# Reworked setup path for the L0 LoRA B matrix: high/low split, a staged SBUF copy, and the order of the setup transposes

A Trainium2 kernel in raw Bass, reviewed for correctness before it was run.

## The reference

~~~python
import numpy as np
import jax
import jax.numpy as jnp
def _softmax(x, axis=-1):
    return jax.nn.softmax(x, axis=axis)
def _gelu(x):
    return jax.nn.gelu(x, approximate=True)
def _silu(x):
    return jax.nn.silu(x)
def _sigmoid(x):
    return jax.nn.sigmoid(x)
def _layernorm(x, axis=-1, eps=1e-05):
    m = jnp.mean(x, axis=axis, keepdims=True)
    v = jnp.var(x, axis=axis, keepdims=True)
    return (x - m) / jnp.sqrt(v + eps)
def _scatter_add(tgt, idx, src, axis=0):
    return tgt.at[idx].add(src)
def _segment_sum(src, seg, n):
    return jax.ops.segment_sum(src, seg, n)
kernel_name = 'mk_adaln_ffn_d2_seqx_r8_6239af'
def setup_inputs(seed: int=0):
    np.random.seed(seed)
    _w = jnp.asarray
    def _rec_inputs():
        import jax
        import jax.numpy as jnp
        _rk = jax.random.key(seed)
        x = -0.000125 + 0.9999 * jax.random.normal(jax.random.fold_in(_rk, 1), (128, 32, 512), jnp.float32)
        _lenS = 32 - jax.random.randint(jax.random.fold_in(_rk, 7), (128,), 0, max(1, 32 // 4) + 1, jnp.int32)
        _lenS2 = 32 - jax.random.randint(jax.random.fold_in(_rk, 8), (128,), 0, max(1, 32 // 4) + 1, jnp.int32)
        cond_128 = 0.0061147 + 1.02565 * jax.random.normal(jax.random.fold_in(_rk, 11), (128, 128), jnp.float32)
        fside_S_0 = -0.022604 + 0.987366 * jax.random.normal(jax.random.fold_in(_rk, 12), (32,), jnp.float32)
        return (x, cond_128, fside_S_0)
    x, cond_128, fside_S_0 = _rec_inputs()
    def _L0_cond_setup():
        import jax, jax.numpy as jnp
        import numpy as np
        K = 8
        T = 1.0
        D_EMBD = 128
        IN_C = 32
        OUT_C = 32
        BS = 32
        H = 512
        HID = 128
        key = jax.random.key(seed)
        ks = jax.random.split(key, 10)
        s = lambda fan_in: 1.0 / np.sqrt(fan_in)
        return {'x': jax.random.normal(ks[0], (BS, IN_C, H), dtype=jnp.float32), 'embedding': jax.random.normal(ks[1], (BS, D_EMBD), dtype=jnp.float32), 'W0': jax.random.normal(ks[2], (D_EMBD, HID), dtype=jnp.float32) * s(D_EMBD), 'b0': jnp.zeros((HID,), dtype=jnp.float32), 'W1': jax.random.normal(ks[3], (HID, HID), dtype=jnp.float32) * s(HID), 'b1': jnp.zeros((HID,), dtype=jnp.float32), 'W2': jax.random.normal(ks[4], (HID, K), dtype=jnp.float32) * s(HID), 'b2': jnp.zeros((K,), dtype=jnp.float32), 'weight': jax.random.normal(ks[5], (K, OUT_C, IN_C, 1), dtype=jnp.float32) * s(IN_C), 'bias_k': jax.random.normal(ks[6], (K, OUT_C), dtype=jnp.float32) * 0.1}
    _L0_cond_all = _L0_cond_setup()
    _L0_cond_in = {k: v for k, v in _L0_cond_all.items() if k in ('W0', 'b0', 'W1', 'b1', 'W2', 'b2', 'weight', 'bias_k')}
    del _L0_cond_all
    def _L0_ffn_setup():
        import jax, jax.numpy as jnp
        import numpy as np
        LORA_R = 16
        SCALE = 16.0 / np.sqrt(16.0)
        NUM_EXPERTS = 4
        TOP_K = 2
        IN_F = 512
        OUT_F = 512
        key = jax.random.key(seed)
        k_x, k_a, k_b, k_r = jax.random.split(key, 4)
        x = jax.random.normal(k_x, (2, 256, IN_F), dtype=jnp.float32)
        A = jax.random.normal(k_a, (NUM_EXPERTS, LORA_R, IN_F), dtype=jnp.float32) * (1.0 / np.sqrt(IN_F))
        B = jax.random.normal(k_b, (NUM_EXPERTS, OUT_F, LORA_R), dtype=jnp.float32) * 0.02
        Wr = jax.random.normal(k_r, (NUM_EXPERTS, IN_F), dtype=jnp.float32) * 0.02
        return {'x': x, 'A': A, 'B': B, 'Wr': Wr}
    _L0_ffn_all = _L0_ffn_setup()
    _L0_ffn_in = {k: v for k, v in _L0_ffn_all.items() if k in ('A', 'B', 'Wr')}
    del _L0_ffn_all
    def _L1_cond_setup():
        import jax, jax.numpy as jnp
        import numpy as np
        from jax import lax
        N, C_IN, L = (32, 32, 512)
        C_OUT, K, GROUPS = (32, 9, 4)
        C_DIM, PAD, STRIDE = (128, 4, 1)
        key = jax.random.key(seed)
        k1, k2, k3, k4, k5 = jax.random.split(key, 5)
        x = jax.random.normal(k1, (N, C_IN, L), dtype=jnp.float32)
        c = jax.random.normal(k2, (N, C_DIM), dtype=jnp.float32)
        weight = jax.random.normal(k3, (C_OUT, C_IN // GROUPS, K), dtype=jnp.float32)
        c_weight = jax.random.normal(k4, (C_OUT, C_DIM), dtype=jnp.float32)
        bias = jax.random.normal(k5, (C_OUT,), dtype=jnp.float32)
        return {'x': x, 'c': c, 'weight': weight, 'c_weight': c_weight, 'bias': bias}
    _L1_cond_all = _L1_cond_setup()
    _L1_cond_in = {k: v for k, v in _L1_cond_all.items() if k in ('weight', 'c_weight')}
    del _L1_cond_all
    def _L1_ffn_setup():
        import jax, jax.numpy as jnp
        import numpy as np
        B, S, IN, OUT = (4, 256, 512, 512)
        E, K, R = (8, 2, 16)
        CAP_FACTOR = 3.0
        ALPHA = 1.0 / R
        LN_EPS = 1e-05
        key = jax.random.key(seed)
        ks = jax.random.split(key, 6)
        return {'x': jax.random.normal(ks[0], (B, S, IN), dtype=jnp.float32), 'weight': jax.random.normal(ks[1], (OUT, IN), dtype=jnp.float32) * 0.02, 'lora_A': jax.random.normal(ks[2], (E, IN, R), dtype=jnp.float32) / np.sqrt(R), 'lora_B': jax.random.normal(ks[3], (E, R, OUT), dtype=jnp.float32) * 0.02, 'gw1': jax.random.normal(ks[4], (4 * E, IN), dtype=jnp.float32) * 0.02, 'gb1': jnp.zeros((4 * E,), dtype=jnp.float32), 'ln_gamma': jnp.ones((4 * E,), dtype=jnp.float32), 'ln_beta': jnp.zeros((4 * E,), dtype=jnp.float32), 'gw2': jax.random.normal(ks[5], (E, 4 * E), dtype=jnp.float32) * 0.02, 'gb2': jnp.zeros((E,), dtype=jnp.float32)}
    _L1_ffn_all = _L1_ffn_setup()
    _L1_ffn_in = {k: v for k, v in _L1_ffn_all.items() if k in ('weight', 'lora_A', 'lora_B', 'gw1', 'gb1', 'ln_gamma', 'ln_beta', 'gw2', 'gb2')}
    del _L1_ffn_all
    return {'x': x, 'cond_128': cond_128, 'fside_S_0': fside_S_0, 'L0_cond_W0': _L0_cond_in['W0'], 'L0_cond_b0': _L0_cond_in['b0'], 'L0_cond_W1': _L0_cond_in['W1'], 'L0_cond_b1': _L0_cond_in['b1'], 'L0_cond_W2': _L0_cond_in['W2'], 'L0_cond_b2': _L0_cond_in['b2'], 'L0_cond_weight': _L0_cond_in['weight'], 'L0_cond_bias_k': _L0_cond_in['bias_k'], 'L0_ffn_A': _L0_ffn_in['A'], 'L0_ffn_B': _L0_ffn_in['B'], 'L0_ffn_Wr': _L0_ffn_in['Wr'], 'L1_cond_weight': _L1_cond_in['weight'], 'L1_cond_c_weight': _L1_cond_in['c_weight'], 'L1_ffn_weight': _L1_ffn_in['weight'], 'L1_ffn_lora_A': _L1_ffn_in['lora_A'], 'L1_ffn_lora_B': _L1_ffn_in['lora_B'], 'L1_ffn_gw1': _L1_ffn_in['gw1'], 'L1_ffn_gb1': _L1_ffn_in['gb1'], 'L1_ffn_ln_gamma': _L1_ffn_in['ln_gamma'], 'L1_ffn_ln_beta': _L1_ffn_in['ln_beta'], 'L1_ffn_gw2': _L1_ffn_in['gw2'], 'L1_ffn_gb2': _L1_ffn_in['gb2']}
def reference(x, cond_128, fside_S_0, L0_cond_W0, L0_cond_b0, L0_cond_W1, L0_cond_b1, L0_cond_W2, L0_cond_b2, L0_cond_weight, L0_cond_bias_k, L0_ffn_A, L0_ffn_B, L0_ffn_Wr, L1_cond_weight, L1_cond_c_weight, L1_ffn_weight, L1_ffn_lora_A, L1_ffn_lora_B, L1_ffn_gw1, L1_ffn_gb1, L1_ffn_ln_gamma, L1_ffn_ln_beta, L1_ffn_gw2, L1_ffn_gb2):
    import jax
    import jax.numpy as jnp
    def _L0_cond_ref(x, embedding, W0, b0, W1, b1, W2, b2, weight, bias_k):
        import jax, jax.numpy as jnp
        import numpy as np
        K = 8
        T = 1.0
        D_EMBD = 128
        IN_C = 32
        OUT_C = 32
        BS = 32
        H = 512
        HID = 128
        h = jax.nn.gelu(embedding @ W0 + b0, approximate=False)
        h = jax.nn.gelu(h @ W1 + b1, approximate=False)
        att = jax.nn.softmax((h @ W2 + b2) / T, axis=-1)
        agg_w = jnp.einsum('bk,koi->boi', att, weight[..., 0])
        agg_b = att @ bias_k
        out = jnp.einsum('boi,bih->boh', agg_w, x) + agg_b[:, :, None]
        return out
    def _L0_ffn_ref(x, A, B, Wr):
        import jax, jax.numpy as jnp
        import numpy as np
        LORA_R = 16
        SCALE = 16.0 / np.sqrt(16.0)
        NUM_EXPERTS = 4
        TOP_K = 2
        IN_F = 512
        OUT_F = 512
        orig_shape = x.shape
        flat = x.reshape(-1, orig_shape[-1])
        logits = flat @ Wr.T
        topk_vals, topk_idx = jax.lax.top_k(logits, TOP_K)
        T = flat.shape[0]
        neg_inf = jnp.finfo(logits.dtype).min
        sparse = jnp.full_like(logits, neg_inf)
        rows = jnp.arange(T)[:, None]
        sparse = sparse.at[rows, topk_idx].set(topk_vals)
        gates = jax.nn.softmax(sparse, axis=-1)
        mid = jnp.einsum('tf,erf->ter', flat, A)
        all_deltas = jnp.einsum('ter,eor->teo', mid, B) * SCALE
        delta = jnp.sum(gates[:, :, None] * all_deltas, axis=1)
        return delta.reshape(*orig_shape[:-1], -1)
    def _L1_cond_ref(x, c, weight, c_weight, bias):
        import jax, jax.numpy as jnp
        import numpy as np
        from jax import lax
        N, C_IN, L = (32, 32, 512)
        C_OUT, K, GROUPS = (32, 9, 4)
        C_DIM, PAD, STRIDE = (128, 4, 1)
        out = lax.conv_general_dilated(x, weight, window_strides=(STRIDE,), padding=[(PAD, PAD)], dimension_numbers=('NCH', 'OIH', 'NCH'), feature_group_count=GROUPS)
        ctx = jnp.einsum('nd,od->no', c, c_weight)
        out = out + ctx[:, :, None] + bias[None, :, None]
        return out
    def _L1_ffn_ref(x, weight, lora_A, lora_B, gw1, gb1, ln_gamma, ln_beta, gw2, gb2):
        import jax, jax.numpy as jnp
        import numpy as np
        B, S, IN, OUT = (4, 256, 512, 512)
        E, K, R = (8, 2, 16)
        CAP_FACTOR = 3.0
        ALPHA = 1.0 / R
        LN_EPS = 1e-05
        orig_shape = x.shape
        xf = x.reshape(-1, orig_shape[-1])
        N = xf.shape[0]
        capacity = int(CAP_FACTOR * N / E)
        h = xf @ gw1.T + gb1
        mu = jnp.mean(h, axis=-1, keepdims=True)
        var = jnp.mean((h - mu) ** 2, axis=-1, keepdims=True)
        h = (h - mu) * jax.lax.rsqrt(var + LN_EPS) * ln_gamma + ln_beta
        h = jax.nn.relu(h)
        gates = h @ gw2.T + gb2
        top_v, top_i = jax.lax.top_k(gates, K)
        top_g = jax.nn.softmax(top_v, axis=-1)
        onehot = (top_i[..., None] == jnp.arange(E)).astype(xf.dtype)
        counts = onehot.sum(axis=0)
        allowed = (counts <= capacity).astype(xf.dtype)
        w = jnp.einsum('nke,nk,ke->ne', onehot, top_g, allowed)
        main = xf @ weight.T
        tmp = jnp.einsum('ni,eir->enr', xf, lora_A)
        tmp = tmp * w.T[:, :, None]
        lora = jnp.einsum('enr,ero->no', tmp, lora_B) * ALPHA
        out = main + lora
        return out.reshape(*orig_shape[:-1], weight.shape[0])
    x = x + _L0_ffn_ref(_L0_cond_ref(x, cond_128, L0_cond_W0, L0_cond_b0, L0_cond_W1, L0_cond_b1, L0_cond_W2, L0_cond_b2, L0_cond_weight, L0_cond_bias_k), L0_ffn_A, L0_ffn_B, L0_ffn_Wr)
    x = x + _L1_ffn_ref(_L1_cond_ref(x, cond_128, L1_cond_weight, L1_cond_c_weight, fside_S_0), L1_ffn_weight, L1_ffn_lora_A, L1_ffn_lora_B, L1_ffn_gw1, L1_ffn_gb1, L1_ffn_ln_gamma, L1_ffn_ln_beta, L1_ffn_gw2, L1_ffn_gb2)
    return x
_drawn_inputs = setup_inputs
def setup_inputs(seed=0):
    import zlib
    import numpy as np
    out = dict(_drawn_inputs(seed))
    spreads = {'L0_cond_b0': (0.0, 0.8),
     'L0_cond_b1': (0.0, 0.572),
     'L0_cond_b2': (0.0, 0.675),
     'L1_ffn_gb1': (0.0, 2.0),
     'L1_ffn_ln_gamma': (1.0, 0.6),
     'L1_ffn_ln_beta': (0.0, 1.643),
     'L1_ffn_gb2': (0.0, 0.1)}
    factors = {'L0_cond_bias_k': 5.209}
    for name, (base, spread) in spreads.items():
        noise = np.random.default_rng([zlib.crc32(name.encode()), seed]).standard_normal(out[name].shape)
        drawn = base * np.exp(spread * noise) if base else spread * noise
        out[name] = jnp.asarray(drawn.astype(out[name].dtype))
    for name, factor in factors.items():
        out[name] = (out[name] * factor).astype(out[name].dtype)
    return out
~~~

## The kernel before

This version passed the check below.

Parts that the change does not touch are left out, as marked.

~~~python
import concourse.bass as bass
from concourse import mybir
from contextlib import ExitStack
def adaln_ffn_kernel(nc: bass.Bass, x, cond, fside, w0, b0, w1, b1, w2, b2, mixw, mixb, ffa, ffb, ffr,
                     convw, ctxw, wmain, lora_a, lora_b, gw1, gb1, gamma, beta, gw2, gb2, out):
    fp32 = mybir.dt.float32
    fp32r = mybir.dt.float32r
    ALU = mybir.AluOpType
    ACT = mybir.ActivationFunctionType
    AXX = mybir.AxisListType.X
    P = 128
    NB, C, H = x.shape
    K0 = mixw.shape[0]
    E0, R0 = ffa.shape[0], ffa.shape[1]
    ER0 = E0 * R0
    UC = ER0 + E0
    SCALE0 = 16.0 / float(R0) ** 0.5
    E1, R1 = lora_a.shape[0], lora_a.shape[2]
    ER1 = E1 * R1
    G1 = gw1.shape[0]
    GC = G1 + ER1
    GB = G1 // R1
    MC = (H + GC) // 2
    TAPS = convw.shape[2]
    CG = convw.shape[1]
    CAPACITY = int(3.0 * NB * C / E1)
    ALPHA = 1.0 / R1
    EPS = 1e-05
    BT = P // C
    NT = 4
    NS = NB // (BT * NT)
    Q = 4
    M = H // Q
    HC = H // P
    G = C // CG
    KC = 3 * C
    NTAP = 16
    ST = NT * H
# ... lines 39 to 41 left out
    with ctx:
        def sb(name, shape, dt=fp32):
            return ctx.enter_context(nc.sbuf_tensor(name, shape, dt))
        def sem(name):
            return ctx.enter_context(nc.semaphore(name))
# ... lines 47 to 113 left out
        def early(parts, shape):
# ... lines 115 to 123 left out
            return a.rearrange(f"p ({' '.join(names)}) -> p {' '.join(names)}",
                               **{k: d for k, d in zip(names[1:], shape[1:])})
        wn = early(P, [HC, H])
        wk = early(P, [C // 4, C])
        wkr = early(P, [C // 4, BT, C])
        bn = early(P, [HC, ER0])
        bn2 = early(P, [HC, 2, ER0])
        aw = early(UC, [H])
        gw1n = early(G1, [H])
        gw2n = early(E1, [NT, G1])
        condn = early(P, [P])
        w0n = early(P, [P])
        w1n = early(P, [P])
        condT = early(P, [P])
        h1 = early(P, [P])
        h2 = early(P, [P])
        w2n = early(P, [K0])
        b0c = early(P, [1])
        b1c = early(P, [1])
        b2b = early(P, [K0])
        mbn = early(K0, [BT, C])
        ctxn = early(C, [P])
        ctxT = early(P, [C])
        bex = early(P, [G * Q * CG])
        fsb = early(P, [C])
        taps = early(C, [C, NTAP])
        att = early(P, [K0])
        atte = early(P, [K0])
        attw = early(P, [4, C])
        attT = early(P, [P])
        attD = early(P, [4, NT * BT])
        sm = early(P, [4])
        pmsum = early(P, [UC])
        def pb(name):
            return ctx.enter_context(nc.psum_tensor(name, [P, 512], fp32))
        ps_a = [pb("ps_a0"), pb("ps_a1")]
        ps_t = pb("ps_t")
        ps_v = pb("ps_v")
        ps_d = [pb("ps_d0"), pb("ps_d1")]
        ps_c = pb("ps_c")
        ps_g = pb("ps_g")
        x1d = nc.dram_tensor("x1d", (NS * NT, P, H), fp32).ap()
        s_x = [sem(f"x_loaded{i}") for i in range(2)]
        s_xf, s_xh, s_x1st = sem("x_first_half_loaded"), sem("x_second_half_loaded"), sem("x_second_step_loaded")
        s_ld = {n: sem(f"ld_{n}") for n in ("cond", "w0", "w1", "w2", "b0", "b1", "b2", "side", "aw", "mixw", "mixb",
                                            "bn", "w", "gate", "ctx", "conv", "lora", "lora_a", "rows", "norm")}
        s_id = sem("ident_steps")
        s_const = sem("consts_ready")
        s_zero = sem("zeros_ready")
        s_wk0 = sem("mix_zeros_ready")
        names = ("condT", "pm", "h1", "ctxT", "b", "h2", "gw1", "att", "ctx", "rs", "attT", "wkr", "bias", "pmsum")
        s_sp = {n: sem(f"setup_ps_{n}") for n in names}
        s_ss = {n: sem(f"setup_sb_{n}") for n in names}
        s_wps, s_whi, s_wlo = sem("w_ps"), sem("w_hi"), sem("w_lo")
        s_mps, s_msa, s_msd = sem("mix_ps"), sem("mix_copied_act"), sem("mix_copied_dve")
        s_mp0 = sem("first_mix_ps")
        s_mbps, s_mbsb = sem("mixbias_ps"), sem("mixbias_sb")
        s_cw, s_bn = sem("convw_ready"), sem("b_doubled")
        s_lbh, s_lb = sem("lora_b_hi"), sem("lora_b_split")
        s_gah, s_gal = sem("ga_hi"), sem("ga_lo")
        s_sd = sem("setup_chain")
        s_attd, s_atte = sem("att_shifted"), sem("att_exp")
        s_attD = sem("att_on_strips")
        s_xtp, s_xt = sem("xT_ps"), sem("xT_copied")
        s_up, s_u = sem("u_ps"), sem("u_copied")
        s_bd, s_vb = sem("mixbd_ready"), sem("vbias_ready")
        s_vp, s_v = sem("v_ps"), sem("v_ready")
        s_df0, s_ex0 = sem("gate0_shifted"), sem("gate0_exp")
        s_c0 = sem("gate0_chain")
        s_gm, s_gtp, s_gt = sem("gm_ready"), sem("gmT_ps"), sem("gmT_copied")
        s_dp, s_x1 = sem("delta_ps"), sem("x1_ready")
        s_x1q0 = [sem(f"first_x1_reordered{t}") for t in range(NT)]
        s_x1q = sem("x1_reordered")
        s_x1w = [sem(f"x1_in_dram_{n}") for n in ("0", "1", "2_3")]
        s_xg = [sem(f"xg_loaded{i}") for i in range(2)]
# ... lines 199 to 221 left out
        o1h_last = [wt_hi[:, :, H:H + P], gmT[:, :].rearrange("p (q m) -> p q m", q=Q)]
        o1l_last = [wt_lo[:, :, H:H + P], b_lo[:, :].rearrange("p (q m) -> p q m", q=Q)]
        ps_last = [ps_d[0], ps_d[1], ps_t, ps_d[0]]
        xs_early = [y_all[:, (NS - 2 + i) * ST:(NS - 1 + i) * ST].rearrange("p (t h) -> p t h", t=NT)
                    for i in range(2)]
        xq0 = [xq[:, 0], xq[:, 1]] + [oT[:, i].rearrange("p b m -> p (b m)").rearrange("p (q m) -> p q m", q=Q)
                                      for i in range(2)]
        lb_hi, lb_lo = b_hi, gms[:, :, :, :].rearrange("p t a c -> p (t a c)")
        yo = [[xT[:, t, :, :].rearrange("p c m -> p (c m)") for t in range(NT)],
              [xg[:, :, :, :, :].rearrange("p i b g m -> p (i b g m)")[:, t * H:(t + 1) * H] for t in range(NT)]]
# ... lines 232 to 234 left out
        MO = C // 4
# ... lines 236 to 269 left out
        def _(sp):
            sp.dma_start(condn, cond).then_inc(s_ld["cond"], 16)
            sp.dma_start(w0n, w0).then_inc(s_ld["w0"], 16)
            sp.dma_start(w1n, w1).then_inc(s_ld["w1"], 16)
            sp.dma_start(ctxn, ctxw).then_inc(s_ld["ctx"], 16)
            sp.dma_start(w2n, w2).then_inc(s_ld["w2"], 16)
            sp.dma_start(aw[0:ER0], ffa.rearrange("e r h -> (e r) h")).then_inc(s_ld["aw"], 16)
# ... lines 277 to 283 left out
            for e in range(E0):
                sp.dma_start(bn[:, :, e * R0:(e + 1) * R0],
                             ffb[e].rearrange("(p c) r -> p c r", c=HC)).then_inc(s_ld["bn"], 16)
            sp.dma_start(xs_early[1], x_v[1]).then_inc(s_x1st, 16)
            sp.dma_start(wn, wmain.rearrange("(c p) h -> p c h", p=P)).then_inc(s_ld["w"], 16)
            sp.dma_start(gw1n, gw1).then_inc(s_ld["gate"], 16)
            sp.dma_start(gw2n, row(gw2, 1, NT)).then_inc(s_ld["gate"], 16)
            sp.dma_start(xs[0][:, :, :], x_v[2]).then_inc(s_x[0], 16)
# ... lines 292 to 365 left out
        def _(pool):
# ... lines 367 to 402 left out
            def bias_mixed(u):
                wait(pool, s_v, u)
                pool.tensor_tensor(vb[:, :, :], row(mixbias[:, bass.ds(u * NT, NT)], 2, UC),
                                   row(rs[:, :], 1, NT), ALU.mult).then_inc(s_vb, 1)
            def rstd(u):
                pool.wait_ge(s_var, u + 1)
                pool.tensor_tensor(small[:, 16, :], small[:, 15, :], mhalf[:, :], ALU.pow).then_inc(s_rstd, 1)
            pool.wait_ge(s_ld["mixw"], 64)
            pool.tensor_copy(wkr, row(wk, 2, BT)).then_inc(s_ss["wkr"], 1)
            pool.wait_ge(s_ld["bn"], 16 * E0)
            pool.tensor_copy(bn2, row(bn, 2, 2)).then_inc(s_bn, 1)
            for d, src in ((gb1_b, gb1), (gb2_b, gb2)):
                pool.dma_start(d[:, :], src.partition_broadcast(P)).then_inc(s_ld["rows"], 16)
            pool.wait_ge(s_const, 4)
            pool.wait_ge(s_mbsb, 1)
            pool.wait_ge(s_ss["rs"], 1)
            bias_mixed(0)
            for d, src in ((gammaT, gamma), (betaT, beta)):
# ... lines 421 to 423 left out
            def o1_low(u, t):
# ... lines 425 to 427 left out
                if at_step(u, NS - 1) and t >= 2:
                    hi, lo = o1h_last[t - 2], o1l_last[t - 2]
                pool.tensor_tensor(lo, o1[t % 2][:, :, :], hi.bitcast(fp32), ALU.subtract).then_inc(s_o1l, 1)
            def step(s, par, k):
                if at_step(s, -1):
# ... lines 433 to 439 left out
                    pool.tensor_tensor(blocks(wt_lo[:, :, H:H + GC]), ga[:, :, :, :],
                                       blocks(wt_hi[:, :, H:H + GC].bitcast(fp32)), ALU.subtract).then_inc(s_gal, 1)
                    o1_low(0, 0)
                    return
# ... lines 444 to 454 left out
                if at_step(s, NS - 2):
                    pool.wait_ge(s_lbh, 1)
                    pool.wait_ge(s_gtp, NS)
                    pool.tensor_tensor(lb_lo, lbn, lb_hi[:, :].bitcast(fp32), ALU.subtract).then_inc(s_lb, 1)
            steps(pool, step, -1, NS - 1)
            def weigh(u, buffer):
# ... lines 461 to 466 left out
            def split(s, par, k):
                if has(s, 2):
                    weigh(s + 2, par)
                if has(s, 0) and has(s, 1):
                    pool.wait_ge(s_lth, s + 2)
                    wait(pool, s_lp, s * NT)
                    pool.tensor_tensor(lt_lo[1 - par][:, :], lt[1 - par][:, :], lt_hi[1 - par][:, :].bitcast(fp32),
                                       ALU.subtract).then_inc(s_ltl, 1)
            steps(pool, split, -1, NS - 1)
        @block.scalar
        def _(act):
# ... lines 478 to 483 left out
            def x_transposed(u, tiles=range(NT)):
                for t in tiles:
                    act.wait_ge(s_xtp, u * NT + t + 1)
                    if t == 0:
                        wait(act, s_up, u)
                    nc.scalar.activation(xT[:, t, :, :].rearrange("p c m -> p (c m)"), ps_a[t % 2][:, :],
                                         ACT.Copy).then_inc(s_xt, 1)
            def u_out(u):
                act.wait_ge(s_up, u + 1)
                wait(act, s_vp, u)
                nc.scalar.activation(u_sb[:, :, :].rearrange("p t c -> p (t c)"), ps_a[0][:, 0:NT * UC],
                                     ACT.Copy).then_inc(s_u, 1)
            def gate0_exp(u):
                act.wait_ge(s_df0, u + 1)
                nc.scalar.activation(sc0[:, 1, :, :], sc0[:, 0, :, :], ACT.Exp).then_inc(s_ex0, 1)
            act.wait_ge(s_sp["h1"], 1)
            act.wait_ge(s_ld["b0"], 16)
            nc.scalar.activation(h1, ps_t[:, 0:P], ACT.Gelu, bias=b0c).then_inc(s_ss["h1"], 1)
            act.wait_ge(s_sp["h2"], 1)
            act.wait_ge(s_ld["b1"], 16)
            nc.scalar.activation(h2, ps_t[:, 0:P], ACT.Gelu, bias=b1c).then_inc(s_ss["h2"], 1)
            act.wait_ge(s_attd, 1)
            nc.scalar.activation(atte, att, ACT.Exp).then_inc(s_atte, 1)
            x_transposed(0)
            u_out(0)
            act.wait_ge(s_sp["bias"], 1)
            nc.scalar.activation(biasT[:, :], ps_t[:, 0:NB], ACT.Copy).then_inc(s_ss["bias"], 1)
            def mix_copied(part, j):
                act.wait_ge(s_mps, part)
                nc.scalar.activation(mix_home(part, j), mix_part(j), ACT.Copy).then_inc(s_msa, 1)
            gate0_exp(0)
            x_transposed(1, (0, 1))
            mix_copied(1, 2)
            mix_copied(1, 3)
            x_transposed(1, (2, 3))
            mix_copied(1, 0)
            mix_copied(1, 1)
            def w_hi(q):
                act.wait_ge(s_wps, q + 1)
                nc.scalar.activation(wt_hi[:, q, 0:H], ps_w[q][:, :], ACT.Copy).then_inc(s_whi, 1)
            def x1_reorder(u, t):
                act.wait_ge(s_x1, u * NT + t + 1)
                if at_step(u, 1) and t < 2:
                    act.wait_ge(s_x1w[t], 16)
                elif t >= 2 and not at_step(u, 0):
                    act.wait_ge(s_x1w[t - 2], (u + 1) * 16)
                elif t == 0:
                    wait(act, s_x1w[2], u * 32)
                dst, done = (xq0[t], s_x1q0[t]) if at_step(u, 0) else (xq[:, t % 2], s_x1q)
                nc.scalar.activation(dst, y_all[:, bass.ds(u * ST + t * H, H)].rearrange("p (m q) -> p q m", q=Q),
                                     ACT.Copy).then_inc(done, 1)
            def o_in(t):
                return ps_t[:, :].rearrange("p (b q o) -> p q b o", q=Q, o=CG)
            def o_hi(u, t):
                act.wait_ge(s_tp, u * NT + t + 1)
                wait(act, s_mp, u * NT + t - 1)
                nc.scalar.activation(o1h[t % 2][:, :, :].rearrange("p q (b o) -> p q b o", o=CG), o_in(t),
                                     ACT.Copy).then_inc(s_o1h, 1)
                nc.scalar.activation(o1[t % 2][:, :, :].rearrange("p q (b o) -> p q b o", o=CG), o_in(t),
                                     ACT.Copy).then_inc(s_o1, 1)
            def step(s, par, k):
                def ga_out(t):
# ... lines 546 to 551 left out
                    if t == 0:
                        wait(act, s_hsr, s)
                    nc.scalar.activation(hs[:, t, :], ps_g[:, at:at + G1], ACT.Copy)
                    nc.scalar.activation(tmp_all[:, bass.ds((s * NT + t) * ER1, ER1)], ps_g[:, at + G1:at + GC],
                                         ACT.Copy).then_inc(s_g, 1)
                def gm_out(u):
                    act.wait_ge(s_gtp, u + 1)
                    wait(act, s_dp, u * NT)
                    nc.scalar.activation(gmT[:, :], ps_t[:, :], ACT.Copy).then_inc(s_gt, 1)
                def gate1_exp():
                    act.wait_ge(s_df1, s)
                    nc.scalar.activation(sc1[:, 2, :, :], sc1[:, 1, :, :], ACT.Exp).then_inc(s_ex1, 1)
                def hidden_out():
                    act.wait_ge(s_htp, s)
                    wait(act, s_rp, s - 1)
                    bank = ps_a[s - (NS - 1)] if at_step(s, NS - 1) or at_step(s, NS) else ps_t
                    nc.scalar.activation(hT[:, :], bank[:, 0:P], ACT.Relu, bias=betaT[:, :], scale=gammaT[:, :])\
                        .then_inc(s_ht, 1)
                def o_plain(t):
# ... lines 571 to 573 left out
                    nc.scalar.activation(o1[t % 2][:, :, :].rearrange("p q (b o) -> p q b o", o=CG), o_in(t),
                                         ACT.Copy).then_inc(s_o1, 1)
                def o_hi_later(t):
                    act.wait_ge(s_o1, s * NT + t + 1)
                    nc.scalar.activation(o1h_last[t - 2], o1[t % 2][:, :, :], ACT.Copy).then_inc(s_o1h, 1)
                if at_step(s, -1):
                    gm_out(0)
# ... lines 581 to 591 left out
                    gate0_exp(1)
                    act.wait_ge(s_ss["gw1"], 1)
                    act.wait_ge(s_ld["lora_a"], 16)
                    nc.scalar.activation(blocks(wt_hi[:, :, H:H + GC]), ga[:, :, :, :], ACT.Copy).then_inc(s_gah, 1)
                    gm_out(1)
                    u_out(2)
# ... lines 598 to 647 left out
                if at_step(s, NS - 2):
                    act.wait_ge(s_ld["lora"], 16)
                    nc.scalar.activation(lb_hi[:, :], lbn, ACT.Copy).then_inc(s_lbh, 1)
                ga_out(3)
            steps(act, step, -1, NS)
            def split(s, par, k):
                if has(s, 1):
                    act.wait_ge(s_ltp, s + 2)
                    wait(act, s_lp, s * NT)
                    wait(act, s_ltl, s - 1)
                    last = nc.scalar.activation(lt_hi[1 - par][:, :], ps_a[1 - par][:, :], ACT.Copy)
                    if has(s, 0):
                        last = nc.scalar.activation(lt[1 - par][:, :], ps_a[1 - par][:, :], ACT.Copy)
                    last.then_inc(s_lth, 1)
            steps(act, split, -1, NS - 1)
        @block.vector
        def _(dve):
            link, n = chain(dve, s_sd, 0)
            V = nc.vector
            def gates0(u):
# ... lines 668 to 674 left out
                link(V.reduce_max(small[:, 0, :], lg, AXX))
                V.tensor_tensor(sc0[:, 0, :, :], lg, row(small[:, 0, :], 2, E0), ALU.subtract).then_inc(s_df0, 1)
                link(V.tensor_tensor(pair0[:, 0], row(lg, 2, E0), row(lg, 3, E0), ALU.is_gt))
                link(V.tensor_tensor(pair0[:, 1], pair0[:, 0], row(upper[:, 0:E0, 0:E0], 1, NT), ALU.mult))
                link(V.reduce_sum(sc0[:, 2], pair0[:, 1], AXX))
                link(V.reduce_sum(sc0[:, 3], pair0[:, 1].rearrange("p t e j -> p t j e"), AXX))
                link(V.tensor_tensor(sc0[:, 4], sc0[:, 2], sc0[:, 3], ALU.subtract))
                link(V.tensor_tensor(sc0[:, 5], sc0[:, 4], row(sel0[:, :], 1, NT), ALU.is_lt))
                dve.wait_ge(s_ex0, u + 1)
# ... lines 684 to 693 left out
                V.tensor_tensor(gms[:, :, 1, :], gm[:, :, :], gms[:, :, 0, :].bitcast(fp32),
                                ALU.subtract).then_inc(s_gm, 1)
                assert n[0] == N_C0, n[0]
            V.memset(wk, 0.0)
            V.memset(attw, 0.0).then_inc(s_wk0, 1)
            dve.wait_ge(s_sp["condT"], 1)
            V.tensor_copy(condT, ps_c[:, 0:P]).then_inc(s_ss["condT"], 1)
            dve.wait_ge(s_sp["ctxT"], 1)
            V.tensor_copy(ctxT, ps_g[:, 0:C]).then_inc(s_ss["ctxT"], 1)
            dve.wait_ge(s_sp["att"], 1)
            dve.wait_ge(s_ld["b2"], 16)
            link(V.tensor_tensor(att, ps_t[:, 0:K0], b2b, ALU.add))
            link(V.reduce_max(sm[:, 0:1], att, AXX))
            V.tensor_scalar(att, att, sm[:, 0:1], None, ALU.subtract).then_inc(s_attd, 1)
            dve.wait_ge(s_wk0, 1)
            dve.wait_ge(s_atte, 1)
            link(V.reduce_sum(sm[:, 1:2], atte, AXX))
            link(V.reciprocal(sm[:, 2:3], sm[:, 1:2]))
            V.tensor_scalar(attw[:, :, 0:K0], row(atte, 1, 4), sm[:, 2:3], None, ALU.mult).then_inc(s_ss["att"], 1)
            dve.wait_ge(s_sp["pm"], 1)
            V.tensor_copy(pm[:, :, :].rearrange("p c u -> p (c u)"), ps_t[:, 0:HC * UC]).then_inc(s_ss["pm"], 1)
            dve.wait_ge(s_sp["ctx"], 1)
            dve.wait_ge(s_ld["side"], 16)
            V.tensor_tensor(bex.rearrange("n (g q o) -> n g q o", q=Q, o=CG),
                            row(ps_g[:, 0:C].rearrange("n (g o) -> n g o", o=CG), 2, Q),
                            row(fsb.rearrange("n (g o) -> n g o", o=CG), 2, Q), ALU.add).then_inc(s_ss["ctx"], 1)
            dve.wait_ge(s_sp["attT"], 1)
            dve.wait_ge(s_const, 4)
            V.tensor_tensor(attD, row(ps_v[:, 0:N0], 1, 4), row(repmask[:, :], 2, N0), ALU.mult).then_inc(s_attD, 1)
            V.tensor_copy(attT, ps_v[:, 0:P]).then_inc(s_ss["attT"], 1)
            dve.wait_ge(s_ss["pm"], 1)
            V.reduce_sum(pmsum, pm[:, :, :].rearrange("p c u -> p u c"), AXX).then_inc(s_ss["pmsum"], 1)
            dve.wait_ge(s_sp["b"], 1)
            b_in = ps_t[:, :].rearrange("p (c m) -> p c m", c=HC)
            link(V.tensor_copy(b_hi[:, :].rearrange("p (m c) -> p c m", c=HC), b_in))
            V.tensor_tensor(b_lo[:, :].rearrange("p (m c) -> p c m", c=HC), b_in,
                            b_hi[:, :].bitcast(fp32).rearrange("p (m c) -> p c m", c=HC),
                            ALU.subtract).then_inc(s_ss["b"], 1)
            dve.wait_ge(s_mp0, 1)
            V.tensor_tensor(mixbd[:, :, :, :], ps_c[:, :].rearrange("p (o t r) -> p t r o", t=NT, r=BT),
                            row(row(repmask[:, :], 1, NT), 3, C), ALU.mult).then_inc(s_bd, 1)
            dve.wait_ge(s_mbps, 1)
            for r in range(BT):
                last = V.tensor_copy(mixbias[C * r:C * r + C, :],
                                     ps_v[C * r:C * r + C, 128:128 + NB].rearrange("p (n r) -> p n r", r=BT)[:, :, r])
            last.then_inc(s_mbsb, 1)
            V.tensor_copy(rs[:, :], ps_v[:, RS0:RS0 + UC]).then_inc(s_ss["rs"], 1)
            gates0(0)
            dve.wait_ge(s_ld["rows"], 16 * 2)
            def y_out(u, t):
                if at_step(u, NS - 1):
                    dve.wait_ge(s_mp, u * NT + t + 1)
                    yt = y_all[:, bass.ds(u * ST + t * H, H)]
                    V.tensor_tensor(yt, ps_last[t][:, :], yt, ALU.add).then_inc(s_y, 1)
                else:
                    dve.wait_ge(s_ma, u * NT + t + 1)
                    yt = y_all[:, bass.ds(u * ST + t * H, MC)]
                    V.tensor_tensor(yt, ps_d[t % 2][:, 0:MC], yt, ALU.add)
                    dve.wait_ge(s_mp, u * NT + t + 1)
                    yt = y_all[:, bass.ds(u * ST + t * H + MC, H - MC)]
                    V.tensor_tensor(yt, ps_g[:, 0:H - MC], yt, ALU.add).then_inc(s_y, 1)
            def w_lo(q):
                dve.wait_ge(s_whi, q + 1)
                V.tensor_tensor(wt_lo[:, q, 0:H], ps_w[q][:, :], wt_hi[:, q, 0:H].bitcast(fp32),
                                ALU.subtract).then_inc(s_wlo, 1)
            def choices_first(u):
                link, n = chain(dve, s_c2, u * N_C2)
                dve.wait_ge(s_rp, u + 1)
                V.tensor_tensor(sc1[:, 0], ps_v[:, 0:NT * E1].rearrange("p (t e) -> p t e", t=NT),
                                row(gb2_b[:, :], 1, NT), ALU.add).then_inc(s_r, 1)
                dve.wait_ge(s_r, u + 1)
                link(V.tensor_tensor(pair1[:, :, :, :], row(sc1[:, 0], 2, E1), row(sc1[:, 0], 3, E1), ALU.is_gt), False)
                link(V.reduce_max(small[:, 4, :], sc1[:, 0], AXX))
                link(V.tensor_tensor(pair1[:, :, :, :], pair1[:, :, :, :], row(upper[:, :, :], 1, NT), ALU.mult), False)
                V.tensor_tensor(sc1[:, 1], sc1[:, 0], row(small[:, 4, :], 2, E1), ALU.subtract).then_inc(s_df1, 1)
                dve.wait_ge(s_c2, u * N_C2 + n[0])
                link(V.reduce_sum(sc1[:, 3], pair1[:, :, :, :], AXX), False)
                link(V.reduce_sum(sc1[:, 4], pair1[:, :, :, :].rearrange("p t e j -> p t j e"), AXX))
                assert n[0] == N_C2A, n[0]
            def choices_counted(u, between=None):
                link, n = chain(dve, s_c2, u * N_C2 + N_C2A)
                link(V.tensor_tensor(sc1[:, 5], sc1[:, 3], sc1[:, 4], ALU.subtract))
                chosen = V.tensor_tensor(oh[:, :, :, :], row(sc1[:, 5], 2, 2), row(sel1[:, :, :], 1, NT), ALU.is_equal)
                if at_step(u, NS - 1):
# ... lines 778 to 819 left out
            def step(s, par, k):
# ... lines 821 to 824 left out
                if at_step(s, -1):
                    for t in range(NT):
                        x1_out(0, t, xs_early[0])
                    dve.wait_ge(s_sp["gw1"], 1)
                    dve.wait_ge(s_zero, 2)
                    for t in range(NT):
                        V.tensor_copy(gw2bd[G1 * t:G1 * t + G1, t, :],
                                      ps_v[G1 * t:G1 * t + G1, Q * G1:Q * G1 + E1])
                    V.tensor_copy(ga[:, 0:GB, :, :], ps_v[:, 0:Q * G1].rearrange("p (q e r) -> p e q r", q=Q, r=R1))\
                     .then_inc(s_ss["gw1"], 1)
                    for j in (1, 3):
                        dve.wait_ge(s_mps, 2)
# ... lines 837 to 845 left out
                    gates0(1)
                    dve.wait_ge(s_ss["bias"], 1)
                    dve.wait_ge(s_x1w[2], 32)
                    o_out(0, 0)
# ... lines 850 to 931 left out
        def _(pe):
            T = nc.tensor
# ... lines 934 to 959 left out
            def main(u, t, phases=range(Q)):
# ... lines 961 to 989 left out
                if phases[-1] == Q - 1:
                    last.then_inc(s_mp, 1)
            def keep_busy(n, bank=ps_d[0]):
                for _ in range(n):
                    T.matmul(bank[:, 0:2 * P], ones[:, :], row(ones[:, :], 1, 2), start=True, stop=True)
            pe.wait_ge(s_id, 2)
            keep_busy(2)
            pe.wait_ge(s_const, 1)
            pe.wait_ge(s_ld["cond"], 16)
            T.transpose(ps_c[:, 0:P], condn, idp).then_inc(s_sp["condT"], 1)
            keep_busy(1)
            pe.wait_ge(s_ld["w0"], 16)
            pe.wait_ge(s_ss["condT"], 1)
            T.matmul(ps_t[:, 0:P], w0n, condT, start=True, stop=True).then_inc(s_sp["h1"], 1)
            keep_busy(1)
            pe.wait_ge(s_ld["ctx"], 16)
            T.transpose(ps_g[:, 0:C], ctxn, ident[0:C, 0:C]).then_inc(s_sp["ctxT"], 1)
            pe.wait_ge(s_ld["w1"], 16)
            pe.wait_ge(s_ss["h1"], 1)
            T.matmul(ps_t[:, 0:P], w1n, h1, start=True, stop=True).then_inc(s_sp["h2"], 1)
            keep_busy(1)
            pe.wait_ge(s_ss["ctxT"], 1)
            T.matmul(ps_g[:, 0:C], condT, ctxT, start=True, stop=True).then_inc(s_sp["ctx"], 1)
            keep_busy(1)
            pe.wait_ge(s_ld["w2"], 16)
            pe.wait_ge(s_ss["h2"], 1)
            T.matmul(ps_t[:, 0:K0], h2, w2n, start=True, stop=True).then_inc(s_sp["att"], 1)
            keep_busy(1)
            pe.wait_ge(s_xf, 16)
            t1(0, xs_early[0], 0)
            t1(0, xs_early[0], 1)
            pe.wait_ge(s_ld["aw"], 32)
            pe.wait_ge(s_attd, 1)
            for c in range(HC):
                last = T.transpose(ps_t[:, c * UC:(c + 1) * UC], aw[:, c * P:(c + 1) * P], ident[0:UC, 0:UC])
            last.then_inc(s_sp["pm"], 1)
            pe.wait_ge(s_ss["att"], 1)
            T.transpose(ps_v[:, 0:P], attw.rearrange("p j k -> p (j k)"), idp).then_inc(s_sp["attT"], 1)
            pe.wait_ge(s_xh, 16)
            pe.wait_ge(s_xt, 1)
            t1(0, xs_early[0], 2)
            pe.wait_ge(s_xt, 2)
            t1(0, xs_early[0], 3)
            pe.wait_ge(s_ss["pm"], 1)
            u_products(0, (0, 1))
            pe.wait_ge(s_bn, 1)
            for c in range(HC):
                last = T.transpose(ps_t[:, c * P:(c + 1) * P], bn2[:, c, :, :].rearrange("p d e -> p (d e)"), idp)
            last.then_inc(s_sp["b"], 1)
            pe.wait_ge(s_attD, 1)
            pe.wait_ge(s_ss["wkr"], 1)
            for o in range(MO):
                last = T.matmul(ps_c[:, o * 4 * N0:(o + 1) * 4 * N0],
                                wkr[:, o, :, :].rearrange("k r i -> k (r i)"),
                                attD.rearrange("p j n -> p (j n)"), start=True, stop=True)
            last.then_inc(s_mp0, 1)
            pe.wait_ge(s_ld["mixb"], 16)
            pe.wait_ge(s_ss["attT"], 1)
            T.matmul(ps_v[:, P:P + NB], mbn.rearrange("k r o -> k (r o)"), attT[0:K0], start=True, stop=True)
            pe.wait_ge(s_ss["pmsum"], 1)
            T.matmul(ps_v[:, RS0:RS0 + UC], ones[:, :], pmsum, start=True, stop=True).then_inc(s_mbps, 1)
            u_products(0, (2, 3))
            pe.wait_ge(s_bd, 1)
            keep_busy(1)
            pe.wait_ge(s_mbsb, 1)
            pe.wait_ge(s_ss["rs"], 1)
            mix(0)
            pe.wait_ge(s_ss["b"], 1)
            T.transpose(ps_t[:, 0:NB], bex, idp).then_inc(s_sp["bias"], 1)
            def mixture(part):
                for o in range(4):
                    for j in range(4):
                        last = T.matmul(ps_m[j][:, o * (NB - N0):(o + 1) * (NB - N0)],
                                        wkr[C * j:C * (j + 1), 4 * part - 4 + o, :, :].rearrange("k r i -> k (r i)"),
                                        attT[C * j:C * (j + 1), N0:NB], start=True, stop=True)
                last.then_inc(s_mps, 1)
            pe.wait_ge(s_x1st, 16)
            pe.wait_ge(s_xt, NT)
            t1(1, xs_early[1], 0)
            t1(1, xs_early[1], 1)
            pe.wait_ge(s_ss["ctx"], 1)
            mixture(1)
            for t in (2, 3):
                pe.wait_ge(s_xt, NT + t - 1)
                t1(1, xs_early[1], t)
            pe.wait_ge(s_ld["gate"], 32)
            pe.wait_ge(s_v, 1)
            for q in range(Q):
                last = T.transpose(ps_v[:, q * G1:(q + 1) * G1],
                                   gw1n.rearrange("p (m q) -> p q m", q=Q)[:, q, :], ident[0:G1, 0:G1])
            T.transpose(ps_v[:, Q * G1:Q * G1 + E1], gw2n.rearrange("e t c -> e (t c)"),
                        ident[0:E1, 0:E1]).then_inc(s_sp["gw1"], 1)
            def w_transposed(q):
                if q == 0:
# ... lines 1084 to 1089 left out
                else:
                    pe.wait_ge(s_msd, 2)
                for c in range(HC):
                    last = T.transpose(ps_w[q][:, c * P:(c + 1) * P], wn[:, c, :].rearrange("p (m q) -> p q m", q=Q)[:, q, :], idp)
                last.then_inc(s_wps, 1)
            u_products(1, (0,))
# ... lines 1096 to 1102 left out
            def o_transposed(u, t):
# ... lines 1104 to 1112 left out
                for b in range(BT):
                    last = T.transpose(ps_t[:, b * P:(b + 1) * P],
                                       oT[:, t % 2, b, :], idp)
                last.then_inc(s_tp, 1)
            def step(s, par, k):
# ... lines 1118 to 1125 left out
                def delta(u, t):
# ... lines 1127 to 1131 left out
                    lhs = gmT[:, t * P:(t + 1) * P]
                    T.matmul(ps_d[t % 2][:, :], lhs, b_hi[:, :], start=True, stop=False)
                    T.matmul(ps_d[t % 2][:, :], lhs, b_lo[:, :], start=False, stop=True).then_inc(s_dp, 1)
                def x_transposed(t):
                    if t == 0:
# ... lines 1137 to 1140 left out
                def gm_transposed(u):
# ... lines 1142 to 1144 left out
                    elif at_step(u, 0):
                        pe.wait_ge(s_ss["bias"], 1)
                    for t in range(NT):
                        last = T.transpose(ps_t[:, t * P:(t + 1) * P],
                                           gms[:, t, :, :].bitcast(fp32).rearrange("p a c -> p (a c)"), idp)
                    last.then_inc(s_gtp, 1)
                def hidden_transposed():
                    pe.wait_ge(s_h, s)
                    bank = ps_t
                    if at_step(s, NS - 1) or at_step(s, NS):
                        bank = ps_a[s - (NS - 1)]
                    else:
                        pe.wait_ge(s_o1, s * NT + 3)
                    T.transpose(bank[:, 0:P], hr[:, :, :].rearrange("p t g -> p (t g)"), idp).then_inc(s_htp, 1)
                def router():
                    pe.wait_ge(s_ht, s)
                    pe.wait_ge(s_v, upto(s + 3, NS))
                    T.matmul(ps_v[:, 0:NT * E1], hT[:, :], gw2bd[:, :, :].rearrange("p t e -> p (t e)"),
                             start=True, stop=True).then_inc(s_rp, 1)
                if at_step(s, -1):
                    gm_transposed(0)
                    u_products(1, (1,))
                    pe.wait_ge(s_gt, 1)
                    pe.wait_ge(s_msa, 4)
                    delta(0, 0)
                    delta(0, 1)
                    u_products(1, (2,))
                    delta(0, 2)
                    delta(0, 3)
                    u_products(1, (3,))
                    pe.wait_ge(s_x1, NT)
                    mixture(2)
                    def x_third(t):
                        pe.wait_ge(s_xt, 2 * NT + max(t - 1, 0))
                        t1(2, xs[0], t)
                    pe.wait_ge(s_x[0], 16)
                    pe.wait_ge(s_u, 2)
                    x_third(0)
                    x_third(1)
                    w_transposed(0)
                    w_transposed(1)
                    x_third(2)
                    x_third(3)
                    pe.wait_ge(s_ss["gw1"], 1)
                    mix(1)
                    w_transposed(2)
                    w_transposed(3)
                    u_products(2, (0, 1))
                    pe.wait_ge(s_cw, 1)
# ... lines 1194 to 1328 left out
_INS = ['x', 'cond_128', 'fside_S_0', 'L0_cond_W0', 'L0_cond_b0', 'L0_cond_W1', 'L0_cond_b1', 'L0_cond_W2',
# ... lines 1330 to 1332 left out
def kernel(**inputs):
# ... lines 1334 to 1339 left out
    for name in _INS:
        a = _np.ascontiguousarray(inputs[name])
        arrays[f"in_{name}_dram"] = a
        args.append(nc.dram_tensor(f"in_{name}_dram", a.shape, _mybir.dt.from_np(a.dtype), kind="ExternalInput").ap())
    shape = _np.shape(inputs['x'])
    args.append(nc.dram_tensor("out_dram", shape, _mybir.dt.float32, kind="ExternalOutput").ap())
# ... lines 1346 to 1349 left out
~~~

## The change

The change takes the B transposes and their high/low split out of the chain that leads to the first mix. PE now transposes B into `ps_t` after the first mixture and U products. DVE rounds it to `b_hi`, and ACT stages an unrounded copy, `b_plain`, in SBUF. The subtraction that makes `b_lo` can then run after the first gates, reading SBUF only, and `ps_t` is freed for the bias transpose before it. PE waits for the finished split only before the first `delta`.

~~~diff
--- before.py
+++ after.py
@@ -153,8 +153,9 @@
         attT = early(P, [P])
         attD = early(P, [4, NT * BT])
         sm = early(P, [4])
         pmsum = early(P, [UC])
+        b_plain = early(P, [HC, P])
         def pb(name):
             return ctx.enter_context(nc.psum_tensor(name, [P, 512], fp32))
         ps_a = [pb("ps_a0"), pb("ps_a1")]
         ps_t = pb("ps_t")
@@ -170,9 +171,9 @@
         s_id = sem("ident_steps")
         s_const = sem("consts_ready")
         s_zero = sem("zeros_ready")
         s_wk0 = sem("mix_zeros_ready")
-        names = ("condT", "pm", "h1", "ctxT", "b", "h2", "gw1", "att", "ctx", "rs", "attT", "wkr", "bias", "pmsum")
+        names = ("condT", "pm", "h1", "ctxT", "b", "h2", "gw1", "att", "ctx", "rs", "attT", "wkr", "bias", "pmsum", "b_hi", "b_plain")
         s_sp = {n: sem(f"setup_ps_{n}") for n in names}
         s_ss = {n: sem(f"setup_sb_{n}") for n in names}
         s_wps, s_whi, s_wlo = sem("w_ps"), sem("w_hi"), sem("w_lo")
         s_mps, s_msa, s_msd = sem("mix_ps"), sem("mix_copied_act"), sem("mix_copied_dve")
@@ -505,8 +506,10 @@
             act.wait_ge(s_attd, 1)
             nc.scalar.activation(atte, att, ACT.Exp).then_inc(s_atte, 1)
             x_transposed(0)
             u_out(0)
+            act.wait_ge(s_sp["b"], 1)
+            nc.scalar.activation(b_plain.rearrange("p c m -> p (c m)"), ps_t[:, :], ACT.Copy).then_inc(s_ss["b_plain"], 1)
             act.wait_ge(s_sp["bias"], 1)
             nc.scalar.activation(biasT[:, :], ps_t[:, 0:NB], ACT.Copy).then_inc(s_ss["bias"], 1)
             def mix_copied(part, j):
                 act.wait_ge(s_mps, part)
@@ -722,14 +725,8 @@
             V.tensor_tensor(attD, row(ps_v[:, 0:N0], 1, 4), row(repmask[:, :], 2, N0), ALU.mult).then_inc(s_attD, 1)
             V.tensor_copy(attT, ps_v[:, 0:P]).then_inc(s_ss["attT"], 1)
             dve.wait_ge(s_ss["pm"], 1)
             V.reduce_sum(pmsum, pm[:, :, :].rearrange("p c u -> p u c"), AXX).then_inc(s_ss["pmsum"], 1)
-            dve.wait_ge(s_sp["b"], 1)
-            b_in = ps_t[:, :].rearrange("p (c m) -> p c m", c=HC)
-            link(V.tensor_copy(b_hi[:, :].rearrange("p (m c) -> p c m", c=HC), b_in))
-            V.tensor_tensor(b_lo[:, :].rearrange("p (m c) -> p c m", c=HC), b_in,
-                            b_hi[:, :].bitcast(fp32).rearrange("p (m c) -> p c m", c=HC),
-                            ALU.subtract).then_inc(s_ss["b"], 1)
             dve.wait_ge(s_mp0, 1)
             V.tensor_tensor(mixbd[:, :, :, :], ps_c[:, :].rearrange("p (o t r) -> p t r o", t=NT, r=BT),
                             row(row(repmask[:, :], 1, NT), 3, C), ALU.mult).then_inc(s_bd, 1)
             dve.wait_ge(s_mbps, 1)
@@ -737,9 +734,17 @@
                 last = V.tensor_copy(mixbias[C * r:C * r + C, :],
                                      ps_v[C * r:C * r + C, 128:128 + NB].rearrange("p (n r) -> p n r", r=BT)[:, :, r])
             last.then_inc(s_mbsb, 1)
             V.tensor_copy(rs[:, :], ps_v[:, RS0:RS0 + UC]).then_inc(s_ss["rs"], 1)
+            dve.wait_ge(s_sp["b"], 1)
+            V.tensor_copy(b_hi[:, :].rearrange("p (m c) -> p c m", c=HC),
+                          ps_t[:, :].rearrange("p (c m) -> p c m", c=HC)).then_inc(s_ss["b_hi"], 1)
             gates0(0)
+            dve.wait_ge(s_ss["b_hi"], 1)
+            dve.wait_ge(s_ss["b_plain"], 1)
+            V.tensor_tensor(b_lo[:, :].rearrange("p (m c) -> p c m", c=HC), b_plain,
+                            b_hi[:, :].bitcast(fp32).rearrange("p (m c) -> p c m", c=HC),
+                            ALU.subtract).then_inc(s_ss["b"], 1)
             dve.wait_ge(s_ld["rows"], 16 * 2)
             def y_out(u, t):
                 if at_step(u, NS - 1):
                     dve.wait_ge(s_mp, u * NT + t + 1)
@@ -1031,12 +1036,8 @@
             pe.wait_ge(s_xt, 2)
             t1(0, xs_early[0], 3)
             pe.wait_ge(s_ss["pm"], 1)
             u_products(0, (0, 1))
-            pe.wait_ge(s_bn, 1)
-            for c in range(HC):
-                last = T.transpose(ps_t[:, c * P:(c + 1) * P], bn2[:, c, :, :].rearrange("p d e -> p (d e)"), idp)
-            last.then_inc(s_sp["b"], 1)
             pe.wait_ge(s_attD, 1)
             pe.wait_ge(s_ss["wkr"], 1)
             for o in range(MO):
                 last = T.matmul(ps_c[:, o * 4 * N0:(o + 1) * 4 * N0],
@@ -1048,14 +1049,18 @@
             T.matmul(ps_v[:, P:P + NB], mbn.rearrange("k r o -> k (r o)"), attT[0:K0], start=True, stop=True)
             pe.wait_ge(s_ss["pmsum"], 1)
             T.matmul(ps_v[:, RS0:RS0 + UC], ones[:, :], pmsum, start=True, stop=True).then_inc(s_mbps, 1)
             u_products(0, (2, 3))
+            pe.wait_ge(s_bn, 1)
+            for c in range(HC):
+                last = T.transpose(ps_t[:, c * P:(c + 1) * P], bn2[:, c, :, :].rearrange("p d e -> p (d e)"), idp)
+            last.then_inc(s_sp["b"], 1)
             pe.wait_ge(s_bd, 1)
-            keep_busy(1)
             pe.wait_ge(s_mbsb, 1)
             pe.wait_ge(s_ss["rs"], 1)
             mix(0)
-            pe.wait_ge(s_ss["b"], 1)
+            pe.wait_ge(s_ss["b_hi"], 1)
+            pe.wait_ge(s_ss["b_plain"], 1)
             T.transpose(ps_t[:, 0:NB], bex, idp).then_inc(s_sp["bias"], 1)
             def mixture(part):
                 for o in range(4):
                     for j in range(4):
@@ -1165,8 +1170,9 @@
                     gm_transposed(0)
                     u_products(1, (1,))
                     pe.wait_ge(s_gt, 1)
                     pe.wait_ge(s_msa, 4)
+                    pe.wait_ge(s_ss["b"], 1)
                     delta(0, 0)
                     delta(0, 1)
                     u_products(1, (2,))
                     delta(0, 2)
~~~

## The check

The check is the build for the chip, then a run in the instruction-level simulator with its race detector on. The run must end, and the outputs must be finite and agree with the reference within bounds. The ways it can end:

A. it passes
B. a data race: two accesses to the same memory (SBUF, PSUM or DRAM) that nothing orders, a PSUM bank conflict among them
C. a semaphore race: a wait that different increments can meet, or an increment or clear that is not ordered with a wait and can change what the wait sees
D. deadlock or hang: instructions wait on each other for ever, whether the build finds the cycle, the simulator stops, or the run times out
E. NaN or inf turns up in an output or on the way
F. wrong values: finite, but they differ from the reference by more than the check allows
G. a read of memory that was never written or still holds another tile's data, or an access out of bounds
H. the build refuses the kernel: no space, an operand or instruction that the hardware rules do not allow, or a check of the builder such as low-precision accumulation
I. the chip stops the program with an error

## The review, before the run

**PSUM bank `ps_t`, the riskiest place.** PE writes the whole bank with four B transposes, and the last one increments `s_sp["b"]`.

Two engines now read that bank:
- ACT runs `act.wait_ge(s_sp["b"], 1)` and then copies `ps_t[:, :]` to `b_plain`.
- DVE runs `dve.wait_ge(s_sp["b"], 1)` and then copies `ps_t[:, :]` to `b_hi`.

Neither waits for the other. ACT has no wait on `s_ss["b_hi"]` before its read. DVE waits for `s_ss["b_plain"]` only after `gates0(0)`, long after its own read. Both reads cover 128 partitions × 512 fp32, so they share every quadrant of one bank.

The Trainium skill's PSUM page says that two different engines on one bank × quadrant at once collide. It includes a ScalarE read against a VectorE read, and says such readers mostly get wrong data.

The times are close. After `s_mp0`, DVE does `mixbd`, four `mixbias` copies and `rs`. Meanwhile PE does two small matmuls, `u_products(0, (2, 3))` and four transposes. ACT reaches its wait after `u_out(0)`, which becomes ready just before the transposes. Each read lasts roughly half a microsecond, so overlap is likely; in any case no semaphore excludes it.

The earlier version kept both B reads on DVE. The visible `w_lo` runs after `s_whi`, so its ACT and DVE reads of `ps_w[q]` are ordered. The new pair is not.

**Other uses of `ps_t`: safe.** The B transposes follow `pe.wait_ge(s_ss["pm"], 1)`, so the previous contents have been read. The `bex` transpose waits for both `b_hi` and `b_plain`. ACT's `biasT` copy follows through `s_sp["bias"]`.

**`b_hi`, `b_lo`, `b_plain`: safe.** DVE waits for `b_hi` and `b_plain` before subtracting. PE has `pe.wait_ge(s_ss["b"], 1)` before `delta(0, 0)`, the only visible reader of both halves. `bex` used to be covered by `s_ss["b"]`. It is now covered by `s_ss["b_hi"]`, a later DVE increment than `ctx`.

**Deadlock: none found.**
- `mix(0)` needs `s_bd`, `s_mbsb` and `rs`, and DVE issues all three before it waits for `s_sp["b"]`.
- PE issues the B transposes before those waits.
- `gates0(0)` needs `s_ex0`. ACT reaches it after `bias`, which needs `b_hi` and `b_plain`, and both come before `gates0(0)`.

**Counts.** Each new semaphore in use gets one increment and is waited for at 1. The removed `link` was the last visible one on the `s_sd` chain. Adding two names to both dictionaries costs four semaphores. The visible total is a little over a hundred, below the 256 on the core, of which some are reserved.

**Space.** `b_plain` takes 512 fp32 per partition. The early buffers rise from about 7402 to 7914 words. If they live in `y_all` between step 2 and `xs_early`, 8192 words are available. The body of `early` is not shown, so the bound and the aliasing remain a small doubt. The last read of `b_plain` precedes `delta(0, 0)`, and so every `x1_out` that needs a delta.

**Layout and numerics: safe.** `b_plain` keeps `(c m)` order as in `ps_t`. `b_hi` and `b_lo` are viewed as `p c m` out of `(m c)`, as before. An ACT Copy of fp32 to fp32 should leave the split's value unchanged.

**`keep_busy(1)` removed.** It only wrote scratch into `ps_d[0]`; no result depends on it.

The least trust belongs to the two unordered full-bank reads of `ps_t`. The remaining doubt is whether the detector reports a read against a read.

A 0.27, B 0.61, C 0.01, D 0.03, E 0.01, F 0.02, G 0.01, H 0.03, I 0.01

Forecast: B

## The result

The version failed with a data race.

~~~text
PsumBankConflict: PSUM bank conflict (core 0): Activation READ(ps_t) and the earlier DVE READ(ps_t) both use PSUM bank 2, partitions 0-31, and nothing orders them: the earlier instruction is DVE instruction #22 and engine Activation is only synchronized with DVE instructions through #15. Two engines may not access one 2048-byte PSUM bank within the same 32-partition quadrant at the same time, reads included and whether or not their bytes overlap (here partitions 0-127 on DVE and 0-127 on Activation): the bank is one single-ported RAM per partition and the hardware does not arbitrate. On trn2 the NEFF runs to completion and NRT reports TRAINIUM_NC_ERROR_TYPE_PSUM_COLLISION (NRT_EXEC_COMPLETED_WITH_ERR, code 1004), a colliding read can return corrupted data and a colliding Activation or DVE write is mostly dropped; measured for every pairing of a PE write, an Activation read or write and a DVE read or write in one block, clean across quadrants and across banks. Order the two with a semaphore wait, or put them on different banks. (neuron-cc's scheduler fences such pairs, in a pass concourse does not run; Tile serializes the accesses to each PSUM bank.)
Prior Instruction I-1453 : DVE TensorCopy wait:S[setup_ps_b]>=1 out=[dt.float32r@b_hi_set:[[512, 128], [1, 4], [4, 128]]] in=[dt.float32@ps_t_set:[[512, 128], [1, 512]]]  update:S[setup_sb_b_hi]++1
Current Instruction I-817 : ACT Activation wait:S[setup_ps_b]>=1 out=[dt.float32@y_all_set+11498:[[16384, 128], [1, 512]]] in=[dt.float32@ps_t_set:[[512, 128], [1, 512]], 0, 1, 0] func=ActivationFunctionType.Copy  update:S[setup_sb_b_plain]++1
~~~

## The repair

A later version passed the same check. Against the failing version:

~~~diff
--- before.py
+++ after.py
@@ -503,18 +503,20 @@
             act.wait_ge(s_sp["h2"], 1)
             act.wait_ge(s_ld["b1"], 16)
             nc.scalar.activation(h2, ps_t[:, 0:P], ACT.Gelu, bias=b1c).then_inc(s_ss["h2"], 1)
             act.wait_ge(s_attd, 1)
             nc.scalar.activation(atte, att, ACT.Exp).then_inc(s_atte, 1)
             x_transposed(0)
             u_out(0)
             act.wait_ge(s_sp["b"], 1)
             nc.scalar.activation(b_plain.rearrange("p c m -> p (c m)"), ps_t[:, :], ACT.Copy).then_inc(s_ss["b_plain"], 1)
+            nc.scalar.activation(b_hi[:, :].rearrange("p (m c) -> p c m", c=HC),
+                                 ps_t[:, :].rearrange("p (c m) -> p c m", c=HC), ACT.Copy).then_inc(s_ss["b_hi"], 1)
             act.wait_ge(s_sp["bias"], 1)
             nc.scalar.activation(biasT[:, :], ps_t[:, 0:NB], ACT.Copy).then_inc(s_ss["bias"], 1)
             def mix_copied(part, j):
                 act.wait_ge(s_mps, part)
                 nc.scalar.activation(mix_home(part, j), mix_part(j), ACT.Copy).then_inc(s_msa, 1)
             gate0_exp(0)
             x_transposed(1, (0, 1))
             mix_copied(1, 2)
             mix_copied(1, 3)
@@ -729,21 +731,18 @@
             dve.wait_ge(s_mp0, 1)
             V.tensor_tensor(mixbd[:, :, :, :], ps_c[:, :].rearrange("p (o t r) -> p t r o", t=NT, r=BT),
                             row(row(repmask[:, :], 1, NT), 3, C), ALU.mult).then_inc(s_bd, 1)
             dve.wait_ge(s_mbps, 1)
             for r in range(BT):
                 last = V.tensor_copy(mixbias[C * r:C * r + C, :],
                                      ps_v[C * r:C * r + C, 128:128 + NB].rearrange("p (n r) -> p n r", r=BT)[:, :, r])
             last.then_inc(s_mbsb, 1)
             V.tensor_copy(rs[:, :], ps_v[:, RS0:RS0 + UC]).then_inc(s_ss["rs"], 1)
-            dve.wait_ge(s_sp["b"], 1)
-            V.tensor_copy(b_hi[:, :].rearrange("p (m c) -> p c m", c=HC),
-                          ps_t[:, :].rearrange("p (c m) -> p c m", c=HC)).then_inc(s_ss["b_hi"], 1)
             gates0(0)
             dve.wait_ge(s_ss["b_hi"], 1)
             dve.wait_ge(s_ss["b_plain"], 1)
             V.tensor_tensor(b_lo[:, :].rearrange("p (m c) -> p c m", c=HC), b_plain,
                             b_hi[:, :].bitcast(fp32).rearrange("p (m c) -> p c m", c=HC),
                             ALU.subtract).then_inc(s_ss["b"], 1)
             dve.wait_ge(s_ld["rows"], 16 * 2)
             def y_out(u, t):
                 if at_step(u, NS - 1):
~~~

## Which parts matter

Each of these was run through the same check:

- only the part of the repair at lines 512 to 512 (from `act.wait_ge(s_sp["bias"], 1)`) of the failing version: failed with a data race, as before
- only the part of the repair at lines 738 to 740 (from `dve.wait_ge(s_sp["b"], 1)`) of the failing version: deadlocked ("DeadlockException: Deadlock detected! / simulate(): machine quiescent with 16 timeline(s) still parked — deadlock: /   core 0 I-1472: parked on SemWait { wait: SyncWait { sync_type: semaphore, id: 189, ant_name: Some("gate0_exp"), wait_mode: sem_ge_imm, wait_value: Some(1), wait_reg: None }, receive_overhead_ns: 7 }")

## Why

**The fault.** After the change, two engines read the whole of PSUM bank `ps_t` behind the same wait. ACT runs `act.wait_ge(s_sp["b"], 1)` and copies `ps_t[:, :]` to `b_plain`. DVE runs `dve.wait_ge(s_sp["b"], 1)` and copies `ps_t[:, :]` to `b_hi`.

That wait orders both reads after PE's transposes. It does not order them against each other. DVE waits for `s_ss["b_plain"]` only after its own read and after `gates0(0)`. ACT never waits for `s_ss["b_hi"]` before its read.

**The numbers in the message.** Count the DVE instructions as printed, from `V.memset(wk, 0.0)`, with `BT` = 128 / 32 = 4:
- two memsets, then `condT` and `ctxT`: 1 to 4
- the attention softmax, up to the write of `attw`: 5 to 10
- `pm`, `bex`, `attD`, `attT`, `pmsum`: 11 to 15
- `mixbd`, four `mixbias` copies, `rs`: 16 to 21
- the copy to `b_hi`: 22

So #22 is the `b_hi` copy and #15 is the `pmsum` reduction. ACT's own last visible wait on DVE is `s_attd`, instruction 7; its later tie to DVE at this point runs through PE. PE's last visible wait on DVE before the B transposes is `pe.wait_ge(s_ss["pmsum"], 1)`. Its waits for `s_bd`, `s_mbsb` and `s_ss["rs"]` come after those transposes. Hence "only synchronized with DVE instructions through #15".

Both reads cover partitions 0 to 127; the message names the first quadrant. The version before the change read the bank twice on DVE alone, so no second engine read B there.

**The repair.** It has two halves, and neither passes alone:
- The added ACT copy to `b_hi`, without removing DVE's copy, still fails with a data race. DVE's read of `ps_t` is still there.
- Removing DVE's wait and copy, without the ACT copy, deadlocks because nothing increments `s_ss["b_hi"]`. PE waits for it before the `bex` transpose, and that transpose increments `s_sp["bias"]`. ACT waits for `s_sp["bias"]` before `gate0_exp(0)`. DVE waits for `s_ex0`, the semaphore named "gate0_exp", inside `gates0(0)`; the tool reports a wait parked on that semaphore.

Together they put both reads of B on one engine's in-order queue. PE's next visible write to the bank, the `bex` transpose, still waits for `b_hi` and `b_plain`. DVE's subtraction reads SBUF only. This cures the conflict rather than hiding it.

`bex` itself is still ordered. `s_ss["b_hi"]` now comes from ACT, but PE also waits for `s_ss["rs"]`, DVE instruction 21, and `bex` is 12.

Neither half of the repair is idle; removing DVE's `s_sp["b"]` wait was not tested apart from removing its copy. The other waits, the place of the PE transposes and the removed `keep_busy(1)` were left as they were, and the repaired version passed.

**Not settled.** Whether the two reads overlapped in simulated time is not shown; the message says only that nothing orders them. A single added `act.wait_ge(s_ss["b_hi"], 1)` before the `b_plain` copy would also order the pair (not run). DVE's `b_hi` copy needs nothing that ACT does after that point in the visible code.

## On a chip

Yes, it could do harm whenever the two reads overlap. The Trainium skill's PSUM page says a ScalarE read and a VectorE read in one bank and quadrant are not arbitrated: the run ends with a collision error (status 1004), and colliding readers mostly get wrong data, here `b_hi` or `b_plain`. The tool message says the same; no chip run of this kernel is shown.

## The review in hindsight

The review was right in letter and place. The deciding step was to list the readers of `ps_t` after `s_sp["b"]` and look for a wait of either on the other: "ACT has no wait on `s_ss["b_hi"]` before its read." It also saw that DVE's wait for `s_ss["b_plain"]` comes after DVE's own read.

Its space estimate also held. It put the early buffers at about 7402 words before `b_plain`, placed from the start of step 2 of `y_all` (word 4096). The message places `b_plain` at 11498, which is 4096 + 7402. It ends at 12010, below `xs_early` at 12288.

One claim stays unproven: "overlap is likely". No run shows it, and the verdict did not need it, because the absence of an order was enough. The stated remaining doubt was whether the detector reports a read against a read. The PSUM page already counts that pair as a collision on the chip, and the check lists a PSUM bank conflict under B.

## What to carry to other kernels

When a change moves one of several PSUM reads to another engine, list every engine that touches that bank and look for a semaphore between each pair, reads against reads included. A shared wait on the producer orders each reader after the producer, never the readers with each other. Keep all reads of the bank on one engine, make the second reader wait for the first, or put the two on different banks; the next writer of the bank must still wait for every read. When a producer moves between engines, move its increment with it: here, dropping the old one without adding the new one deadlocked.
